# A change to a kernel

A Trainium2 kernel in raw Bass. Each change is traced through the code before it is run; then its result is given, and at the end why.

## The inputs

From the reference program:

~~~python
kernel_name = 'mk_adj_preln_d1_adj_r2_ddd8a1'
~~~

The reference program's inputs, by name, type and shape:

~~~text
x: float32 [64, 128, 128]
adj: float32 [64, 128, 128]
L0_gnn_w_se: float32 [3, 128]
L0_gnn_b_se: float32 [3]
L0_gnn_conv1_w: float32 [128, 128, 1]
L0_gnn_bn1_g: float32 [128]
L0_gnn_bn1_b: float32 [128]
L0_gnn_bn1_m: float32 [128]
L0_gnn_bn1_v: float32 [128]
L0_gnn_conv2_w: float32 [128, 128, 17]
L0_gnn_bn2_g: float32 [128]
L0_gnn_bn2_b: float32 [128]
L0_gnn_bn2_m: float32 [128]
L0_gnn_bn2_v: float32 [128]
L0_gnn_w_msg: float32 [128, 128]
L0_gnn_b_msg: float32 [128]
L0_gnn_w_ih: float32 [384, 256]
L0_gnn_b_ih: float32 [384]
L0_gnn_w_hh: float32 [384, 128]
L0_gnn_b_hh: float32 [384]
~~~

## The kernel

This version passes the check below. Parts that the changes do not touch are left out, as marked.

~~~python
from contextlib import ExitStack
import concourse.bass as bass
from concourse import mybir
F32 = mybir.dt.float32
F32R = mybir.dt.float32r
BF16 = mybir.dt.bfloat16
ALU = mybir.AluOpType
ACT = mybir.ActivationFunctionType
AX = mybir.AxisListType
EPS = 1e-5
GB = 4
QUAD = 32
def gnn_block(nc, x, adj, w_se, b_se, conv1_w, bn1_g, bn1_b, bn1_m, bn1_v, conv2_w, bn2_g, bn2_b, bn2_m, bn2_v,
              w_msg, b_msg, w_ih, b_ih, w_hh, b_hh, out):
    NB, N, D = x.shape
    NSE = w_se.shape[0]
    TAPS = conv2_w.shape[2]
    PB = 2 * GB
    NP = NB // PB
    GC = GB * N
    PC = PB * N
    MS = D + NSE + 1
    VN = N // 4
# ... lines 24 to 26 left out
    VC = 2 * VW
    ctx = ExitStack()
    with ctx:
        def sb(name, shape, dt=F32):
            return ctx.enter_context(nc.sbuf_tensor(name, shape, dt))
        def sem(name):
            return ctx.enter_context(nc.semaphore(name))
# ... lines 34 to 43 left out
        c1_nat = sb("c1_nat", [D, D])
        msg_nat = sb("msg_nat", [D, D])
        PHASE, C0, C1, S0, S1, CS = 0, 4, 5, 6, 7, 8
        SHIFTS4, SHIFTS5 = (-2, -1, 0, 1), (-2, -1, 0, 1, 2)
        PRODUCTS = {"g": (CS, -1, SHIFTS4, 0), "g0": (S1, -1, SHIFTS4, 0), "g1": (S0, 0, SHIFTS5, 1),
                    "a": (C0, -1, SHIFTS4, 0), "a0": (PHASE + 0, 0, SHIFTS5, 0), "a1": (PHASE + 2, 0, SHIFTS5, 1),
                    "b": (C1, -1, SHIFTS4, 0), "b0": (PHASE + 1, 0, SHIFTS5, 0), "b1": (PHASE + 3, 0, SHIFTS5, 1)}
        FIRST_MAT, CONV1, count = {}, 0, 1
# ... lines 52 to 54 left out
        HH = count
# ... lines 56 to 59 left out
        w_ms = sb("w_ms", [D, MS])
# ... lines 61 to 63 left out
        TAPW, FW, FDW, GDW = D * TAPS, 2 * 9 * D, 2 * 5 * D, 8 * D
# ... lines 65 to 69 left out
        f_nat = place[:, at["f_nat"]:at["f_nat"] + FW].rearrange("o (f j i) -> o f j i", f=2, i=D)
        f_d = place[:, at["f_d"]:at["f_d"] + FDW].rearrange("o (f j i) -> o f j i", f=2, i=D)
# ... lines 72 to 84 left out
        x_slots = [sb(f"x_slot{i}", [N, PB, D])[:, :, :] for i in range(2)]
# ... lines 86 to 92 left out
        sq_sum = sb("sq_sum", [N, PB])
        sq_mean = sb("sq_mean", [N, PB])
        neg_mean = sb("neg_mean", [N, PB])
        var_eps = sb("var_eps", [N, PB])
        rstd = sb("rstd", [N, PB])
# ... lines 98 to 103 stand in the diff
        a1_f = sb("a1_f", [D, 9, 2, VPAD * GB])
        a1_hi = sb("a1_hi", [D, 9, 2, VPAD * GB], F32R)
        a1_lo = sb("a1_lo", [D, 9, 2, VPAD * GB], F32R)
        ms_b = sb("ms_b", [N, PB, MS])
        s_sq = sb("s_sq", [N, PB, NSE])
# ... lines 109 to 120 left out
        bank = [ctx.enter_context(nc.psum_tensor(f"bank{k}", [128, GC], F32)) for k in range(8)]
        B_CA, B_CB, B_R, B_Z, B_HN, B_N, B_F0, B_F1 = range(8)
        B_F = (B_F0, B_F1)
        vecs_in, msgw_in, c1_in, c2_in, gruw_in, bias_in = (sem(n) for n in (
            "vecs_in", "msgw_in", "c1_in", "c2_in", "gruw_in", "bias_in"))
        vecs_in_pool = sem("vecs_in_pool")
        x_in = [[sem(f"x_in{i}_{k}") for k in range(2)] for i in range(4)]
        adj_in_sem = [sem(f"adj_in_sem{k}") for k in range(2)]
        out_done = [sem(f"out_done{k}") for k in range(2)]
        const_set, dve_const = sem("const_set"), sem("dve_const")
        vecT_done, vcol_ready, bn_rstd_ready, bn_chain = (sem(n) for n in (
            "vecT_done", "vcol_ready", "bn_rstd_ready", "bn_chain"))
        comb_g, comb_neg, comb_f, comb_copy, comb_d = (sem(n) for n in (
            "comb_g", "comb_neg", "comb_f", "comb_copy", "comb_d"))
        msgT_done, w_ms_ready = sem("msgT_done"), sem("w_ms_ready")
# ... lines 136 to 142 stand in the diff
        ssq_ready, emb_ready, part_ready, rest_ready, dist_in_ready = (sem(n) for n in (
            "ssq_ready", "emb_ready", "part_ready", "rest_ready", "dist_in_ready"))
        distT_done, dlT_ready, drT_ready, adjT_ready, dist_done = (sem(n) for n in (
            "distT_done", "dlT_ready", "drT_ready", "adjT_ready", "dist_done"))
        edge_ready, edgem_ready = sem("edge_ready"), sem("edgem_ready")
        nmp_done, nmphi_ready, nmplo_ready = sem("nmp_done"), sem("nmphi_ready"), sem("nmplo_ready")
        product_done = {n: sem(f"{n}_done") for n in ("g", "g1", "a", "a1", "b", "b1")}
        gs_ready, t_ready, h_added, a_added, b_added = (sem(n) for n in (
            "gs_ready", "t_ready", "h_added", "a_added", "b_added"))
        convf_ready, convhi_ready, convlo_ready = sem("convf_ready"), sem("convhi_ready"), sem("convlo_ready")
        gru_hn_done, gru_r_done, gru_z_done, gru_n_done = (sem(n) for n in (
            "gru_hn_done", "gru_r_done", "gru_z_done", "gru_n_done"))
        tr_ready, tz_ready, hhn_ready, hn_ready, npre_ready = (sem(n) for n in (
            "tr_ready", "tz_ready", "hhn_ready", "hn_ready", "npre_ready"))
        zh_ready, ngate_ready, zn_ready, gru_ready = (sem(n) for n in (
            "zh_ready", "ngate_ready", "zn_ready", "gru_ready"))
        outT_done, y_ready = sem("outT_done"), sem("y_ready")
        def wait(eng, s, value):
            if value > 0:
                eng.wait_ge(s, value)
        def half(k):
            return slice(k * GC, (k + 1) * GC)
        def x_count(s):
            return 64 * (s // 4 + 1)
        def column_parts(last):
# ... lines 168 to 173 stand in the diff
            return ap.unsqueeze(1).broadcast_to([128, 2, VC])
# ... lines 175 to 182 stand in the diff
        EMB = NSE + 1
        ONE_SLOT = len(PAIRS) * EMB
        DIST_OPS = 3 + 3 + 1
# ... lines 186 to 194 left out
        def _(sp):
            def load_x(s, k):
                src = x[s * PB + k * GB:s * PB + (k + 1) * GB].rearrange("b (v r) d -> r v b d", r=4)
                for r in range(4):
                    sp.dma_start(x_slots[s % 4][r * VN:(r + 1) * VN, k * GB:(k + 1) * GB, :], src[r]
                                 ).then_inc(x_in[s % 4][k], 16)
            def load_adj(s, k):
                src = adj[s * PB + k * GB:s * PB + (k + 1) * GB].rearrange("b (c r) m -> c b (r m)", r=4)
# ... lines 203 to 217 stand in the diff
            sp.dma_start(ih_nat, w_ih.rearrange("(a o) i -> o a i", a=3)).then_inc(gruw_in, 16)
            load_x(1, 0)
            load_x(1, 1)
# ... lines 221 to 228 stand in the diff
                if s + 2 < NP:
                    for k in range(2):
# ... lines 231 to 252 stand in the diff
            pool.memset(halves[:, :], -0.5).then_inc(const_set, 1)
            pool.wait_ge(const_set, 2)
            pool.affine_select(out=ident[:, :], in_=ident[:, :], compare_op=ALU.not_equal, fill=1.0, base=0,
# ... lines 256 to 261 left out
            def norm_rstd(i, graphs):
                pool.wait_ge(vareps_ready, i + 1)
                pool.tensor_tensor(rstd[:, graphs], var_eps[:, graphs], halves[:, graphs], ALU.pow
                                   ).then_inc(rstd_ready, 1)
                pool.wait_ge(rstd_ready, i + 1)
                pool.wait_ge(mean_ready, i + 1)
# ... lines 268 to 271 left out
            norm_rstd(0, slice(0, GB))
            norm_rstd(1, slice(GB, PB))
            pool.wait_ge(vcol_ready, 1)
            pool.tensor_scalar(bn_rstd[:, :], vcol[:, 3:8:4], EPS, None, ALU.add).then_inc(bn_rstd_ready, 1)
            pool.wait_ge(bn_rstd_ready, 1)
            pool.tensor_tensor(bn_rstd[:, :], bn_rstd[:, :], halves[:, 0:2], ALU.pow).then_inc(bn_rstd_ready, 1)
            pool.wait_ge(comb_f, 2)
            pool.wait_ge(comb_copy, 4)
            pool.tensor_tensor(f_d[:, 1, 0:4, :], f_nat[:, 1, 0:8:2, :], f_nat[:, 1, 1:8:2, :], ALU.subtract
                               ).then_inc(comb_d, 1)
            pool.wait_ge(comb_d, 3)
            pool.tensor_tensor(f_nat[:, 1, 2:9:2, :], f_nat[:, 1, 2:9:2, :], f_nat[:, 1, 1:8:2, :], ALU.subtract
                               ).then_inc(comb_d, 1)
            for t in range(1, NP):
# ... lines 286 to 293 stand in the diff
                act.dma_start(vecs[row:row + 1, :], src.rearrange("(a d) -> a d", a=1)).then_inc(vecs_in, 16)
            def weights_high(c):
                mats = chunks[c]
                act.wait_ge(wT_done, c + 1)
                act.activation(w_hi[:, mats[0]:mats[-1] + 1, :], bank[chunk_bank[c]][:, 0:len(mats) * D],
# ... lines 299 to 305 stand in the diff
                    act.activation(x_norm[:, b, :], x_slots[s % 4][:, b, :], ACT.Identity, bias=norm_bias[:, b:b + 1],
                                   scale=rstd[:, b:b + 1]).then_inc(xnorm_ready, 1)
            def tap_copies():
                act.wait_ge(c2_in, 16)
                act.activation(f_nat[:, 0, 0, :], taps_nat[:, 0, :], ACT.Copy).then_inc(comb_copy, 1)
                act.activation(f_nat[:, 1, 8, :], taps_nat[:, 16, :], ACT.Copy).then_inc(comb_copy, 1)
                act.activation(f_d[:, 1, 4, :], taps_nat[:, 16, :], ACT.Copy).then_inc(comb_copy, 1)
                act.activation(g_d[:, 4, :], taps_nat[:, 1, :], ACT.Copy, scale=-1.0).then_inc(comb_neg, 1)
            def last_tap_copy():
                act.wait_ge(comb_f, 1)
                act.activation(f_d[:, 0, 4, :], f_nat[:, 0, 8, :], ACT.Copy).then_inc(comb_copy, 1)
            def h_copies(t, k):
                p = t % 2
                act.wait_ge(hT_done, 2 * t + k + 1)
# ... lines 320 to 325 stand in the diff
                wait(act, sums_ready, 4 * t)
                act.activation(a1_f[:, 0:4, k, blocks(0, VN)],
                               bank[B_F[k]][:, :].rearrange("p (r w) -> p r w", r=4), ACT.Relu, bias=bn_shift[:, 0:1], scale=bn_scale[:, 0:1]).then_inc(a1f_ready, 1)
            def a1_high_sums(t):
                wait(act, product_done["b1"], t)
# ... lines 331 to 333 left out
            def a1_high_phases(t):
                act.wait_ge(a1f_ready, 2 * t + 2)
                wait(act, product_done["b1"], t)
                act.activation(a1_hi[:, 0:4, :, blocks(0, VN)], a1_f[:, 0:4, :, blocks(0, VN)], ACT.Copy
                               ).then_inc(a1hi_ready, 1)
# ... lines 339 to 341 left out
            def dist_sides_out(t):
# ... lines 343 to 351 left out
            def edges(t, k):
                act.wait_ge(dist_done, 2 * t + k + 1)
                wait(act, edgem_ready, 2 * t + k)
                act.activation(edge, bank[dist_banks(t)[k]][:, :], ACT.Exp).then_inc(edge_ready, 1)
            def nmp_high(t, k):
                act.wait_ge(nmp_done, 2 * t + k + 1)
                act.activation(nmp_hi[t % 2][:, half(k)], bank[B_F[k]][:, :], ACT.Copy).then_inc(nmphi_ready, 1)
# ... lines 359 to 368 left out
            def hh_n_half(s, k):
                act.wait_ge(gru_hn_done, 2 * s + k + 1)
                wait(act, hn_ready, 2 * s + k)
                act.activation(hh_n, bank[B_HN][:, :], ACT.Identity, bias=gru_b[:, 2:3], scale=0.5
                               ).then_inc(hhn_ready, 1)
            def gate_r(s, k, i=0, cols=slice(0, GC)):
                act.wait_ge(gru_r_done, 2 * s + k + 1 + i)
                wait(act, hn_ready, 2 * s + k)
                act.activation(t_r[:, cols], bank[R_BANKS[i]][:, cols], ACT.Tanh, bias=gru_b[:, 0:1], scale=0.5
                               ).then_inc(tr_ready, 1)
            def gate_z(s, k, i=0, cols=slice(0, GC)):
                act.wait_ge(gru_z_done, 2 * s + k + 1 + i)
                wait(act, zn_ready, 2 * s + k)
                act.activation(t_z[:, cols], bank[Z_BANKS[i]][:, cols], ACT.Tanh, bias=gru_b[:, 1:2], scale=0.5
                               ).then_inc(tz_ready, 1)
            def gate_n(s, k, i=0, cols=slice(0, GC)):
                act.wait_ge(npre_ready, 2 * s + k + 1 + i)
# ... lines 386 to 398 stand in the diff
                conv1_out(0, 1)
                weights_high(3)
                message_relu(0)
                act.wait_ge(dve_const, 2)
                a1_high_sums(0)
                a1_high_phases(0)
                weights_high(4)
# ... lines 406 to 419 stand in the diff
                weights_high(9)
                weights_high(10)
# ... lines 422 to 438 stand in the diff
                if s + 2 < NP:
                    x_normed(s + 2, 0)
                gate_n(s, 0)
                if s + 2 < NP:
                    x_normed(s + 2, 1)
                hh_n_half(s, 1)
            def iteration(s):
# ... lines 446 to 464 left out
                if ahead:
                    a1_high_sums(t)
                    a1_high_phases(t)
                hh_n_half(s, 0)
                if ahead:
# ... lines 470 to 478 stand in the diff
            gate_r(NP - 1, 1, *first)
            gate_z(NP - 1, 1, *first)
            gate_r(NP - 1, 1, *second)
            gate_n(NP - 1, 1, *first)
            gate_z(NP - 1, 1, *second)
            gate_n(NP - 1, 1, *second)
        @block.vector
        def _(dve):
            dve.memset(a1_f[:, :, :, 0:VOFF * GB], 0.0).then_inc(dve_const, 1)
            dve.memset(a1_f[:, :, :, (VOFF + VN) * GB:VPAD * GB], 0.0).then_inc(dve_const, 1)
# ... lines 489 to 491 left out
            dve.memset(w_ms[:, D + NSE:MS], 0.0).then_inc(dve_const, 1)
# ... lines 493 to 503 left out
            def x_moments(i, done, graphs):
                dve.wait_ge(stats_ready, done)
                wait(dve, xnorm_ready, done - graphs.stop)
                even, odd = stats[:, graphs, 1], stats[:, graphs, 4]
                dve.tensor_tensor(halves_sum[:, graphs], even, odd, ALU.add).then_inc(parts_ready, 1)
                dve.tensor_tensor(halves_diff[:, graphs], even, odd, ALU.subtract).then_inc(parts_ready, 1)
# ... lines 510 to 512 left out
                dve.tensor_tensor(diff_sq[:, graphs], halves_diff[:, graphs], halves_diff[:, graphs], ALU.mult
                                  ).then_inc(parts2_ready, 1)
                dve.tensor_scalar(sq_mean[:, graphs], sq_sum[:, graphs], 1.0 / D, EPS, ALU.mult, ALU.add
                                  ).then_inc(parts2_ready, 1)
                dve.tensor_scalar(neg_mean[:, graphs], halves_sum[:, graphs], -0.5, None, ALU.mult).then_inc(mean_ready, 1)
# ... lines 518 to 523 stand in the diff
                dve.wait_ge(hhi_ready, 2 * t + k + 1)
                dve.tensor_tensor(h_lo[p][:, half(k)], h_f[p][:, half(k)], h_hi[p][:, half(k)].bitcast(F32),
                                  ALU.subtract).then_inc(hlo_ready, 1)
            def phase_sums(t):
                dve.wait_ge(a1f_ready, 2 * t + 2)
                wait(dve, a1hi_ready, 2 * t)
                wait(dve, a1lo_ready, 2 * t)
# ... lines 531 to 540 left out
            def a1_low_sums(t):
                dve.wait_ge(a1hi_ready, 2 * t + 1)
                dve.tensor_tensor(a1_lo[:, 4:9, :, blocks(-1, VN)], a1_f[:, 4:9, :, blocks(-1, VN)],
                                  a1_hi[:, 4:9, :, blocks(-1, VN)].bitcast(F32), ALU.subtract).then_inc(a1lo_ready, 1)
            def a1_low_phases(t):
                dve.wait_ge(a1hi_ready, 2 * t + 2)
                dve.tensor_tensor(a1_lo[:, 0:4, :, blocks(0, VN)], a1_f[:, 0:4, :, blocks(0, VN)],
                                  a1_hi[:, 0:4, :, blocks(0, VN)].bitcast(F32), ALU.subtract).then_inc(a1lo_ready, 1)
            def messages(t):
# ... lines 550 to 556 left out
            def dist_sides(t):
# ... lines 558 to 589 left out
            def adj_transposed(t, k):
                dve.wait_ge(adj_in_sem[k], 16 * (N // QUAD) * (t + 1))
                wait(dve, edgem_ready, 2 * (t - 1) + k + 1)
                dve.transpose(adj_T[k][:, :].rearrange("m (b n) -> m b n", b=GB), adj_in[k][:, :, 3:3 + 4 * N:4]
                              ).then_inc(adjT_ready, 1)
            def masked_edges(t, k):
                dve.wait_ge(adjT_ready, 2 * t + k + 1)
                dve.wait_ge(edge_ready, 2 * t + k + 1)
                wait(dve, nmp_done, 2 * (t - 1) + k + 1)
                dve.tensor_tensor(edge_m[k][:, :], adj_T[k][:, :], edge, ALU.mult).then_inc(edgem_ready, 1)
            def nmp_low(t, k):
                dve.wait_ge(nmphi_ready, 2 * t + k + 1)
                dve.tensor_tensor(nmp_lo[t % 2][:, half(k)], bank[B_F[k]][:, :],
                                  nmp_hi[t % 2][:, half(k)].bitcast(F32), ALU.subtract).then_inc(nmplo_ready, 1)
            def both(ap):
                return ap.rearrange("p (q w) -> p q w", q=2)
            def common_part(s):
# ... lines 607 to 613 left out
            def residual(s, e):
                dve.wait_ge(t_ready, s + 1)
                wait(dve, convf_ready, 4 * (s - 1) + 2 * (e + 1))
                hs = h_f[s % 2][:, :].rearrange("p (k q e w) -> p e q k w", k=2, q=2, e=2)[:, e]
                sums, ts = (ap.rearrange("p (q k w) -> p q k w", q=2, k=2) for ap in (pre[e], t_sum))
                dve.tensor_tensor(sums, ts, hs, ALU.add).then_inc(h_added, 1)
            def parity_part(s, e):
                dve.wait_ge(product_done["ab"[e]], s + 1)
                dve.wait_ge(h_added, 2 * s + e + 1)
                dve.scalar_tensor_tensor(both(pre[e]), twice(bank[B_CA][:, 0:VC]), bn_scale[:, 1:2], both(pre[e]),
                                         ALU.mult, ALU.add).then_inc((a_added, b_added)[e], 1)
            def conv_out(s, e, k):
# ... lines 626 to 632 left out
                to = conv_f[:, half(k)].rearrange("p (q e w) -> p e q w", q=2, e=2)[:, e]
                product, rest = (ap.rearrange("p (q k w) -> p k q w", q=2, k=2)[:, k]
# ... lines 635 to 642 left out
            def n_hidden(s, k, i=0, cols=slice(0, GC)):
                dve.wait_ge(tr_ready, 2 * s + k + 1 + i)
                dve.wait_ge(hhn_ready, 2 * s + k + 1)
                wait(dve, gru_ready, 2 * s + k)
                dve.scalar_tensor_tensor(n_buf[:, cols], t_r[:, cols], 1.0, hh_n[:, cols], ALU.add, ALU.mult
                                         ).then_inc(hn_ready, 1)
            def n_argument(s, k, i=0, cols=slice(0, GC)):
                dve.wait_ge(gru_n_done, 2 * s + k + 1 + i)
                dve.wait_ge(hn_ready, 2 * s + k + 1 + i)
                dve.tensor_tensor(n_buf[:, cols], bank[N_BANKS[i]][:, cols], n_buf[:, cols], ALU.add
                                  ).then_inc(npre_ready, 1)
            def z_times_h(s, k, i=0, cols=slice(0, GC)):
                dve.wait_ge(tz_ready, 2 * s + k + 1 + i)
                wait(dve, outT_done, 2 * (s - 1) + k + 1)
                hs = h_f[s % 2][:, k * GC + cols.start:k * GC + cols.stop]
                dve.scalar_tensor_tensor(z_h[k][:, cols], t_z[:, cols], 1.0, hs, ALU.add, ALU.mult).then_inc(zh_ready, 1)
            def z_times_n(s, k, i=0, cols=slice(0, GC)):
                dve.wait_ge(ngate_ready, 2 * s + k + 1 + i)
                dve.scalar_tensor_tensor(n_buf[:, cols], t_z[:, cols], 1.0, n_buf[:, cols], ALU.subtract, ALU.mult
                                         ).then_inc(zn_ready, 1)
            def gates_out(s, k, i=0, cols=slice(0, GC)):
                dve.wait_ge(zh_ready, 2 * s + k + 1 + i)
                dve.wait_ge(zn_ready, 2 * s + k + 1 + i)
                dve.tensor_tensor(z_h[k][:, cols], z_h[k][:, cols], n_buf[:, cols], ALU.subtract).then_inc(gru_ready, 1)
            def result(s, k, src, i=0, cols=slice(0, GC)):
                graphs = slice(k * GB + cols.start // N, k * GB + cols.stop // N)
                dve.wait_ge(outT_done, 2 * s + k + 1 + i)
                xs = x_slots[s % 4][:, graphs, :]
                dve.scalar_tensor_tensor(xs, bank[src][:, cols].rearrange("p (b d) -> p b d", d=D), 0.5, xs, ALU.mult,
                                         ALU.add).then_inc(y_ready, 1)
            def weights_low(c):
                part = slice(chunks[c][0], chunks[c][-1] + 1)
                dve.wait_ge(w_hi_ready, c + 1)
                dve.tensor_tensor(w_lo[:, part, :],
                                  bank[chunk_bank[c]][:, 0:len(chunks[c]) * D].rearrange("p (m d) -> p m d", d=D),
                                  w_hi[:, part, :].bitcast(F32), ALU.subtract).then_inc(w_lo_ready, 1)
            def odd_differences(f):
                dve.wait_ge(c2_in, 16)
                even = taps_nat[:, 2 - 2 * f:17 - 2 * f:2, :]
                dve.tensor_tensor(f_nat[:, f, 1 - f:9 - f, :], even, taps_nat[:, 1:16:2, :], ALU.subtract
                                  ).then_inc(comb_f, 1)
            def first_differences():
                dve.tensor_tensor(g_d[:, 0:4, :], taps_nat[:, 3:16:4, :], taps_nat[:, 1:14:4, :], ALU.subtract
                                  ).then_inc(comb_g, 1)
                dve.tensor_tensor(g_d[:, 5:8, :], taps_nat[:, 3:12:4, :], taps_nat[:, 5:14:4, :], ALU.subtract
                                  ).then_inc(comb_g, 1)
            def second_differences():
                dve.wait_ge(comb_f, 1)
                dve.wait_ge(comb_copy, 4)
                dve.tensor_tensor(f_d[:, 0, 0:4, :], f_nat[:, 0, 0:8:2, :], f_nat[:, 0, 1:8:2, :], ALU.subtract
                                  ).then_inc(comb_d, 1)
                dve.wait_ge(comb_d, 1)
                dve.tensor_tensor(f_nat[:, 0, 2:9:2, :], f_nat[:, 0, 2:9:2, :], f_nat[:, 0, 1:8:2, :], ALU.subtract
                                  ).then_inc(comb_d, 1)
            def vector_columns():
                dve.wait_ge(vecT_done, 1)
                dve.tensor_copy(vcol[:, :], bank[B_Z][:, 0:NVEC]).then_inc(vcol_ready, 1)
                dve.wait_ge(vcol_ready, 1)
                dve.tensor_copy(w_ms[:, D:D + NSE], vcol[:, 14:NVEC]).then_inc(w_ms_ready, 1)
                dve.tensor_tensor(gru_s[:, :], vcol[:, 8:10], vcol[:, 11:13], ALU.add).then_inc(bn_chain, 1)
                dve.tensor_scalar(gru_b[:, 2:3], vcol[:, 13:14], 0.5, None, ALU.mult).then_inc(bn_chain, 1)
                dve.tensor_copy(gru_b[:, 3:4], vcol[:, 10:11]).then_inc(bn_chain, 1)
                dve.wait_ge(bn_chain, 3)
                dve.tensor_scalar(gru_b[:, 0:2], gru_s[:, :], 0.5, None, ALU.mult).then_inc(bn_chain, 1)
            def norm_columns():
                dve.wait_ge(bn_rstd_ready, 2)
                dve.tensor_tensor(bn_scale[:, :], vcol[:, 0:8:4], bn_rstd[:, :], ALU.mult).then_inc(bn_chain, 1)
                dve.wait_ge(bn_chain, 5)
                dve.tensor_tensor(bn_ms[:, :], vcol[:, 2:8:4], bn_scale[:, :], ALU.mult).then_inc(bn_chain, 1)
                dve.wait_ge(bn_chain, 6)
                dve.tensor_tensor(bn_shift[:, :], vcol[:, 1:8:4], bn_ms[:, :], ALU.subtract).then_inc(bn_chain, 1)
            def first_pair():
                x_stats(0, 0)
# ... lines 716 to 721 stand in the diff
                vector_columns()
                odd_differences(0)
                first_differences()
                norm_columns()
                second_differences()
                h_low(0, 0)
                weights_low(1)
                h_low(0, 1)
                weights_low(2)
                dve.wait_ge(bias_in, 32)
                dve.wait_ge(dve_const, DVE_CONSTS)
                messages(0)
                phase_sums(0)
                weights_low(3)
                dist_sides(0)
                a1_low_sums(0)
# ... lines 738 to 786 stand in the diff
                z_times_h(s, 0)
                z_times_n(s, 0)
                gates_out(s, 0)
            def iteration(s):
# ... lines 791 to 830 left out
                if ahead:
                    a1_low_sums(t)
                    a1_low_phases(t)
# ... lines 834 to 842 stand in the diff
            end = (NP - 1, 1)
            result(NP - 1, 0, END_OUT_BANKS[0])
            n_hidden(*end, *first)
            n_argument(*end, *first)
# ... lines 847 to 857 left out
        def _(pe):
# ... lines 859 to 864 left out
            def conv2_product(s, name, first=0, stop=5):
                kind, begin, shifts, side = PRODUCTS[name]
                order = sorted(shifts, key=abs)
                dst = bank[B_CA if len(name) == 1 else B_CB][:, side * VC:(side + 1) * VC]
                dst = dst.rearrange("p (k w) -> p k w", k=2)
# ... lines 870 to 894 left out
                for shift in order[first:stop]:
                    lo, hi = max(0, begin - shift), min(VN, VN - shift)
                    cols = blocks(lo + shift, hi + shift)
                    final = shift == order[-1]
# ... lines 899 to 906 stand in the diff
                for b in range(GB):
                    tr = pe.transpose(by_graph(bank[B_F[k]])[:, b], x_norm[:, k * GB + b, :], ident[:, :])
                tr.then_inc(hT_done, 1)
            def conv1(t, k):
# ... lines 911 to 935 stand in the diff
                pe.wait_ge(a1f_ready, 2 * t + 2)
                for k in range(2):
                    cols = slice(k * N // 2, (k + 1) * N // 2)
                    for side, dst in ((dist_l, B_F0), (dist_r, B_F1)):
# ... lines 940 to 965 left out
            def gru_products(s, k, between=None):
# ... lines 967 to 1027 left out
            def weight_transposes(c):
# ... lines 1029 to 1051 left out
            def split_done(count):
                pe.wait_ge(w_hi_ready, count)
                pe.wait_ge(w_lo_ready, count)
            def keep_warm(count):
                for _ in range(count):
                    pe.matmul(bank[B_CB][:, 0:128], ident[:, :], ident[:, :], start=True, stop=True)
            def distances_1():
                distances(1, 0)
                distances(1, 1)
            def aggregate_1():
                aggregate(1, 0)
                aggregate(1, 1)
            def first_pair():
                pe.wait_ge(const_set, 4)
                keep_warm(8)
                pe.wait_ge(msgw_in, 16)
                pe.transpose(bank[B_Z][:, D:2 * D], msg_nat[:, :], ident[:, :]).then_inc(msgT_done, 1)
                weight_transposes(0)
                pe.wait_ge(w_ms_ready, 1)
                pe.wait_ge(vecs_in, 16 * 8)
                pe.wait_ge(vecs_in_pool, 16 * 3)
                pe.transpose(bank[B_Z][:, 0:NVEC], vecs[:, :], ident[0:NVEC, 0:NVEC]).then_inc(vecT_done, 1)
                h_transposes(0, 0)
                keep_warm(2)
                h_transposes(0, 1)
                weight_transposes(1)
                weight_transposes(2)
                pe.wait_ge(w_ms_ready, 2)
                messages(0)
                split_done(1)
                conv1(0, 0)
                conv1(0, 1)
                weight_transposes(3)
                weight_transposes(4)
                keep_warm(8)
                dist_transposes(0)
                conv2_product(0, "g")
                weight_transposes(5)
                distances(0, 0)
                distances(0, 1)
                conv2_product(0, "g0")
                weight_transposes(6)
                conv2_product(0, "g1")
                aggregate(0, 0)
                aggregate(0, 1)
# ... lines 1097 to 1118 stand in the diff
                ahead = t < NP
                if ahead:
                    h_transposes(t, 0)
                    h_transposes(t, 1)
# ... lines 1123 to 1150 left out
                conv2_product(s, "b0")
                if ahead:
                    aggregate(t, 0)
                conv2_product(s, "b1")
                gru_products(s, 0, (lambda: aggregate(t, 1)) if ahead else None)
                gru_products(s, 1)
            first_pair()
            gru_products(0, 0, distances_1)
            gru_products(0, 1, aggregate_1)
            for s in range(1, NP):
                iteration(s)
            pe.wait_ge(convf_ready, 4 * NP)
            out_transposes(NP - 1, 0, END_OUT_BANKS[0])
            pe.wait_ge(hhn_ready, 2 * NP)
            pe.wait_ge(tr_ready, 2 * NP)
            out_transposes(NP - 1, 1, END_OUT_BANKS[1], range(GB // 2))
# ... lines 1167 to 1183 left out
~~~

## The check

Each version is built for the chip and then run in the instruction-level simulator with its race detector on. The run must end, and the outputs must be finite and agree with the reference within bounds. A version can fail by a data race, a semaphore race, a deadlock, NaN or inf, wrong values, a read of memory that it has not written, or a refusal by the build. The simulator fills memory that was never written with NaN and refuses most reads of bytes that still belong to an earlier tile.

## Change 1, to the kernel above

~~~diff
--- before.py
+++ after.py
@@ -98,6 +98,7 @@
         norm_bias = sb("norm_bias", [N, PB])
         x_norm = sb("x_norm", [N, PB, D])
         edge = x_norm[:, 0:GB, :].rearrange("n b d -> n (b d)")
+        h_g = [x_norm[:, k * GB:(k + 1) * GB, :].rearrange("n b d -> n (b d)") for k in range(2)]
         h_f = [sb(f"h_f{p}", [D, PC]) for p in range(2)]
         h_hi = [sb(f"h_hi{p}", [D, PC], F32R) for p in range(2)]
         h_lo = [sb(f"h_lo{p}", [D, PC], F32R) for p in range(2)]
@@ -136,7 +137,8 @@
         wT_done, w_hi_ready, w_lo_ready = sem("wT_done"), sem("w_hi_ready"), sem("w_lo_ready")
         stats_ready, parts_ready, parts2_ready, mean_ready, vareps_ready, rstd_ready, nbias_ready, xnorm_ready = (sem(n) for n in (
             "stats_ready", "parts_ready", "parts2_ready", "mean_ready", "vareps_ready", "rstd_ready", "nbias_ready", "xnorm_ready"))
-        hT_done, hf_ready, hhi_ready, hlo_ready = (sem(n) for n in ("hT_done", "hf_ready", "hhi_ready", "hlo_ready"))
+        hT_done, hf_ready, hhi_ready, hg_ready, hlo_ready = (sem(n) for n in (
+            "hT_done", "hf_ready", "hhi_ready", "hg_ready", "hlo_ready"))
         conv1_done, a1f_ready, sums_ready, a1hi_ready, a1lo_ready = (sem(n) for n in (
             "conv1_done", "a1f_ready", "sums_ready", "a1hi_ready", "a1lo_ready"))
         msg_done, msb_ready, msg_ready = sem("msg_done"), sem("msb_ready"), sem("msg_ready")
@@ -168,6 +170,8 @@
             if not last:
                 return [(0, slice(0, GC))]
             return [(i, slice(i * GC // 2, (i + 1) * GC // 2)) for i in range(2)]
+        def by_graph(ap):
+            return ap[:, :].rearrange("p (n b) -> p b n", b=GB)
         def blocks(first, last):
             return slice((VOFF + first) * GB, (VOFF + last) * GB)
         def twice(ap):
@@ -175,8 +179,10 @@
         chunks = [[CONV1]] + [list(range(k, min(k + GB, NMAT))) for k in range(1, NMAT, GB)]
         CHUNKS = len(chunks)
         chunk_bank = [(B_N, B_HN)[c % 2] for c in range(CHUNKS)]
+        def chunk_of(mat):
+            return (mat - 1) // GB + 1
         def chunks_for(product):
-            return (FIRST_MAT[product] + len(PRODUCTS[product][2]) - 1 + GB - 1) // GB + 1
+            return chunk_of(FIRST_MAT[product] + len(PRODUCTS[product][2]) - 1) + 1
         CHUNKS_G1 = chunks_for("g1")
         CHUNKS_CONV = chunks_for("b1")
         PAIRS = [(a, b) for a in range(3) for b in range(3 - a)]
@@ -203,15 +209,12 @@
                 for i in range(4):
                     sp.dma_start(adj_in[k][i * QUAD:(i + 1) * QUAD, :, 3 - i:3 - i + 4 * N], src
                                  ).then_inc(adj_in_sem[k], 16)
-            def store_y(s, k, graphs=slice(0, GB)):
-                to = slice(s * PB + k * GB + graphs.start, s * PB + k * GB + graphs.stop)
-                dst = out[to].rearrange("b (v r) d -> r v b d", r=4)
-                for r in range(4):
-                    sp.dma_start(dst[r], x_slots[s % 4][r * VN:(r + 1) * VN,
-                                                        k * GB + graphs.start:k * GB + graphs.stop, :]
-                                 ).then_inc(out_done[k], 16)
+            def store_y(s, b):
+                sp.dma_start(out[s * PB + b].rearrange("(v r) d -> r v d", r=4),
+                             x_slots[s % 4][:, b, :]).then_inc(out_done[b // GB], 16)
             load_x(0, 0)
-            load_x(0, 1)
+            sp.dma_start(c1_nat[:, :], conv1_w.rearrange("o i k -> o (i k)")).then_inc(c1_in, 16)
+            sp.dma_start(msg_nat[:, :], w_msg).then_inc(msgw_in, 16)
             load_adj(0, 0)
             load_adj(0, 1)
             sp.dma_start(hh_nat, w_hh.rearrange("(a o) i -> o a i", a=3)).then_inc(gruw_in, 16)
@@ -221,8 +224,8 @@
             for k in range(2):
                 sp.wait_ge(adjT_ready, k + 1)
                 load_adj(1, k)
-            sp.wait_ge(wT_done, CHUNKS)
-            for s in (2, 3):
+            for s, weights in ((2, chunk_of(HH + 2) + 1), (3, CHUNKS)):
+                sp.wait_ge(wT_done, weights)
                 for k in range(2):
                     load_x(s, k)
             def iteration(s):
@@ -231,22 +234,20 @@
                         sp.wait_ge(adjT_ready, 2 * (s + 1) + k + 1)
                         load_adj(s + 2, k)
                 if s > 0:
-                    for k in range(2):
-                        sp.wait_ge(y_ready, 2 * (s - 1) + k + 1)
-                        store_y(s - 1, k)
+                    for b in range(PB):
+                        sp.wait_ge(y_ready, 2 * (s - 1) + b // GB + 1)
+                        store_y(s - 1, b)
                 if s > 0 and s + 3 < NP:
                     for k in range(2):
                         sp.wait_ge(out_done[k], 64 * s)
                         load_x(s + 3, k)
             for s in range(NP):
                 iteration(s)
-            sp.wait_ge(y_ready, 2 * NP - 1)
-            store_y(NP - 1, 0)
-            for i, cols in column_parts(True):
-                sp.wait_ge(y_ready, 2 * NP + i)
-                store_y(NP - 1, 1, slice(cols.start // N, cols.stop // N))
+            for b in range(PB):
+                sp.wait_ge(y_ready, 2 * NP - 1 + b // GB + b // (PB - GB // 2))
+                store_y(NP - 1, b)
             sp.wait_ge(out_done[0], 64 * NP)
-            sp.wait_ge(out_done[1], 64 * (NP + 1))
+            sp.wait_ge(out_done[1], 64 * NP)
         @block.gpsimd
         def _(pool):
             pool.memset(ident[:, :], 0.0).then_inc(const_set, 1)
@@ -286,8 +287,9 @@
                 norm_rstd(t + 1, slice(0, PB))
         @block.scalar
         def _(act):
-            act.dma_start(c1_nat[:, :], conv1_w.rearrange("o i k -> o (i k)")).then_inc(c1_in, 16)
-            act.dma_start(msg_nat[:, :], w_msg).then_inc(msgw_in, 16)
+            second = x[GB:PB].rearrange("b (v r) d -> r v b d", r=4)
+            for r in range(4):
+                act.dma_start(x_slots[0][r * VN:(r + 1) * VN, GB:PB, :], second[r]).then_inc(x_in[0][1], 16)
             act.dma_start(c2_nat, conv2_w.rearrange("o i k -> o (i k)")).then_inc(c2_in, 16)
             act.dma_start(vecs[14:NVEC, :], w_se).then_inc(vecs_in, 16)
             for row, src in enumerate((bn1_g, bn1_b, bn1_m, bn1_v, bn2_g, bn2_b, bn2_m)):
@@ -299,7 +301,10 @@
                                ACT.Copy).then_inc(w_hi_ready, 1)
             def x_normed(s, k):
                 act.wait_ge(nbias_ready, (k if s == 0 else s + 1) + 1)
+                if s == 0:
+                    act.wait_ge(xnorm_ready, GB)
                 wait(act, hT_done, 2 * (s - 1) + k + 1)
+                wait(act, msg_done, 3 * s)
                 if k == 0:
                     wait(act, edgem_ready, 2 * s)
                 for b in range(k * GB, (k + 1) * GB):
@@ -320,6 +325,8 @@
                 wait(act, zh_ready, 2 * (t - 2) + k + 1)
                 act.activation(h_f[p][:, half(k)], bank[B_F[k]][:, :], ACT.Relu).then_inc(hf_ready, 1)
                 act.activation(h_hi[p][:, half(k)], bank[B_F[k]][:, :], ACT.Relu).then_inc(hhi_ready, 1)
+                act.activation(h_g[k].rearrange("p (b n) -> p b n", b=GB), by_graph(bank[B_F[k]]), ACT.Relu
+                               ).then_inc(hg_ready, 1)
             def conv1_out(t, k):
                 act.wait_ge(conv1_done, 2 * t + k + 1)
                 wait(act, a1lo_ready, 2 * t)
@@ -386,13 +393,12 @@
                 act.activation(n_buf[:, cols], n_buf[:, cols], ACT.Tanh, bias=gru_b[:, 3:4]).then_inc(ngate_ready, 1)
             def first_pair():
                 weights_high(0)
-                x_normed(0, 0)
-                tap_copies()
                 x_normed(0, 1)
                 h_copies(0, 0)
-                last_tap_copy()
+                tap_copies()
                 h_copies(0, 1)
                 weights_high(1)
+                last_tap_copy()
                 weights_high(2)
                 act.wait_ge(bn_chain, 7)
                 conv1_out(0, 0)
@@ -406,14 +412,14 @@
                 dist_sides_out(0)
                 g_scaled(0)
                 edges(0, 0)
+                weights_high(5)
                 edges(0, 1)
-                weights_high(5)
                 weights_high(6)
+                nmp_high(0, 0)
+                nmp_high(0, 1)
+                weights_high(7)
                 x_normed(1, 1)
                 x_normed(1, 0)
-                weights_high(7)
-                nmp_high(0, 0)
-                nmp_high(0, 1)
                 weights_high(8)
                 h_copies(1, 0)
                 h_copies(1, 1)
@@ -422,17 +428,25 @@
                 weights_high(11)
                 conv1_out(1, 0)
                 conv1_out(1, 1)
+                weights_high(12)
                 message_relu(1)
-                weights_high(12)
                 weights_high(13)
-                dist_sides_out(1)
                 conv_high(0, 0)
                 conv_high(0, 1)
                 a1_high_sums(1)
+                a1_high_phases(1)
+                dist_sides_out(1)
+                hh_n_half(0, 0)
                 edges(1, 0)
-                a1_high_phases(1)
-                hh_n_half(0, 0)
+                gate_r(0, 0)
                 edges(1, 1)
+                gate_z(0, 0)
+                x_normed(2, 1)
+                gate_n(0, 0)
+                nmp_high(1, 0)
+                nmp_high(1, 1)
+                x_normed(2, 0)
+                hh_n_half(0, 1)
             def gates(s):
                 gate_r(s, 0)
                 gate_z(s, 0)
@@ -470,9 +484,6 @@
                     nmp_high(t, 1)
                 gates(s)
             first_pair()
-            gates(0)
-            nmp_high(1, 0)
-            nmp_high(1, 1)
             for s in range(1, NP):
                 iteration(s)
             first, second = column_parts(True)
@@ -518,6 +529,12 @@
                 dve.wait_ge(parts2_ready, 2 * (i + 1))
                 dve.scalar_tensor_tensor(var_eps[:, graphs], diff_sq[:, graphs], 0.25, sq_mean[:, graphs], ALU.mult,
                                          ALU.add).then_inc(vareps_ready, 1)
+            def x_normed_first():
+                dve.wait_ge(rstd_ready, 1)
+                dve.wait_ge(mean_ready, 1)
+                for b in range(GB):
+                    dve.tensor_scalar(x_norm[:, b, :], x_slots[0][:, b, :], neg_mean[:, b:b + 1], rstd[:, b:b + 1],
+                                      ALU.add, ALU.mult).then_inc(xnorm_ready, 1)
             def h_low(t, k):
                 p = t % 2
                 dve.wait_ge(hf_ready, 2 * t + k + 1)
@@ -716,6 +733,7 @@
                 x_moments(0, GB, slice(0, GB))
                 x_stats(0, 1)
                 x_moments(1, PB, slice(GB, PB))
+                x_normed_first()
                 dve.wait_ge(msgT_done, 1)
                 dve.tensor_copy(w_ms[:, 0:D], bank[B_Z][:, D:2 * D]).then_inc(w_ms_ready, 1)
                 weights_low(0)
@@ -738,49 +756,56 @@
                 a1_low_phases(0)
                 weights_low(4)
                 adj_transposed(0, 0)
+                masked_edges(0, 0)
                 adj_transposed(0, 1)
-                masked_edges(0, 0)
-                odd_differences(1)
                 masked_edges(0, 1)
                 weights_low(5)
+                odd_differences(1)
                 x_stats(1, 0)
                 x_stats(1, 1)
                 x_moments(2, 2 * PB, slice(0, PB))
+                common_part(0)
                 weights_low(6)
-                common_part(0)
-                residual(0, 0)
-                residual(0, 1)
-                weights_low(7)
                 nmp_low(0, 0)
                 nmp_low(0, 1)
+                residual(0, 0)
+                weights_low(7)
                 parity_part(0, 0)
+                residual(0, 1)
                 weights_low(8)
+                conv_out(0, 0, 0)
+                conv_out(0, 0, 1)
+                weights_low(9)
                 h_low(1, 0)
                 h_low(1, 1)
-                weights_low(9)
+                weights_low(10)
+                parity_part(0, 1)
+                weights_low(11)
                 messages(1)
-                conv_out(0, 0, 0)
-                conv_out(0, 0, 1)
-                weights_low(10)
-                weights_low(11)
-                parity_part(0, 1)
-                dist_sides(1)
+                weights_low(12)
                 phase_sums(1)
-                weights_low(12)
-                weights_low(13)
-                adj_transposed(1, 0)
-                adj_transposed(1, 1)
                 conv_out(0, 1, 0)
                 conv_out(0, 1, 1)
+                weights_low(13)
                 conv_low(0, 0)
                 conv_low(0, 1)
+                dist_sides(1)
                 a1_low_sums(1)
-                masked_edges(1, 0)
                 a1_low_phases(1)
-                masked_edges(1, 1)
                 x_stats(2, 0)
                 x_stats(2, 1)
                 x_moments(3, 3 * PB, slice(0, PB))
+                adj_transposed(1, 0)
+                masked_edges(1, 0)
+                adj_transposed(1, 1)
+                masked_edges(1, 1)
+                n_hidden(0, 0)
+                n_argument(0, 0)
+                z_times_h(0, 0)
+                nmp_low(1, 0)
+                z_times_n(0, 0)
+                nmp_low(1, 1)
+                gates_out(0, 0)
             def gates(s):
                 n_hidden(s, 0)
                 n_argument(s, 0)
@@ -834,9 +859,6 @@
                     nmp_low(t, 1)
                 gates(s)
             first_pair()
-            gates(0)
-            nmp_low(1, 0)
-            nmp_low(1, 1)
             for s in range(1, NP):
                 iteration(s)
             first, second = column_parts(True)
@@ -899,8 +921,6 @@
                     split_product(dst[:, :, lo * GB:hi * GB], FIRST_MAT[name] + shifts.index(shift), a1_hi[:, kind, :, cols],
                                   a1_lo[:, kind, :, cols], shift == order[0], final,
                                   product_done.get(name) if final else None)
-            def by_graph(ap):
-                return ap[:, :].rearrange("p (n b) -> p b n", b=GB)
             def h_transposes(t, k):
                 pe.wait_ge(xnorm_ready, PB * t + GB * (k + 1))
                 wait(pe, nmplo_ready, 2 * (t - 1) + k + 1)
@@ -911,25 +931,22 @@
                 p = t % 2
                 pe.wait_ge(hhi_ready, 2 * t + k + 1)
                 pe.wait_ge(hlo_ready, 2 * t + k + 1)
+                pe.wait_ge(hg_ready, 2 * t + k + 1)
                 if t == 1 and k == 1:
                     pe.wait_ge(msb_ready, 3 * t + 1)
                 split_product(bank[B_F[k]][:, :], CONV1, h_hi[p][:, half(k)], h_lo[p][:, half(k)], True, True,
                               conv1_done)
             def messages(t):
-                p = t % 2
                 banks = msg_banks(t)
                 for c, (b0, b1) in enumerate(MSG_PARTS):
-                    pe.wait_ge(hf_ready, 2 * t + 1 + (c > 0))
-                    if t == 1 and c == 0:
-                        pe.wait_ge(hf_ready, 2 * t + 2)
-                        pe.wait_ge(hhi_ready, 2 * t + 2)
+                    pe.wait_ge(hg_ready, 2 * t + 1 + (c > 0 or t == 1))
                     if t == 1 and c > 0:
                         pe.wait_ge(edge_ready, 2)
                     if t > 1:
                         pe.wait_ge((hhn_ready, tr_ready, tz_ready)[c], 2 * (t - 1))
                     for b in range(b0, b1):
                         m = pe.matmul(bank[banks[c]][:, (b - b0) * MS:(b - b0 + 1) * MS],
-                                      by_graph(h_f[p][:, half(b // GB)])[:, b % GB], w_ms[:, :], start=True, stop=True)
+                                      h_g[b // GB][:, b % GB * N:(b % GB + 1) * N], w_ms[:, :], start=True, stop=True)
                     m.then_inc(msg_done, 1)
             def dist_transposes(t):
                 pe.wait_ge(dist_in_ready, DIST_OPS * (t + 1))
@@ -1097,22 +1114,22 @@
                 weight_transposes(7)
                 conv2_product(0, "a")
                 weight_transposes(8)
+                conv2_product(0, "a0")
+                weight_transposes(9)
                 h_transposes(1, 0)
                 h_transposes(1, 1)
-                conv2_product(0, "a0")
-                weight_transposes(9)
-                messages(1)
                 conv2_product(0, "a1")
                 weight_transposes(10)
+                messages(1)
+                weight_transposes(11)
+                conv2_product(0, "b")
                 conv1(1, 0)
                 conv1(1, 1)
-                weight_transposes(11)
-                conv2_product(0, "b")
                 weight_transposes(12)
                 conv2_product(0, "b0")
-                dist_transposes(1)
                 weight_transposes(13)
                 conv2_product(0, "b1")
+                dist_transposes(1)
                 split_done(CHUNKS)
             def iteration(s):
                 t = s + 1
~~~

### Trace

1. Hunks in order.
 - `h_g` is two views, `x_norm[:, k*GB:(k+1)*GB]`; `edge` is already a view of half 0.
 - New semaphore `hg_ready`; helpers `by_graph` (moved up) and `chunk_of`.
 - `store_y(s, b)`: one DMA per graph, 16 on `out_done[b // GB]`.
 - SP and ACT swap first loads: `c1_nat`, `msg_nat` to SP, `x_slots[0]` half 1 to ACT.
 - `load_x(2)` waits for `wT_done` at `chunk_of(HH + 2) + 1`.
 - ACT: `x_normed` gains `xnorm_ready` (s = 0) and `msg_done` waits; `h_copies` writes `h_g`; `first_pair` is reordered and absorbs `gates(0)`.
 - DVE: `x_normed_first`; `first_pair` reordered.
 - PE: `conv1` waits `hg_ready`; `messages` reads `h_g`; `first_pair` reordered.

2. `chunks_for`: old (m + 3)//4 + 1 with m the last matrix; new (m - 1)//4 + 1 + 1, which is the same number. The helper changes no count.

3. `store_y`. Source `x_slots[s % 4][:, b, :]` is [128, 128]; destination "(v r) d -> r v d" is [4, 32, 128]. Order: r*32 + v is the partition, the same as the old `r * VN` rows. Are unequal shapes accepted? The Trainium skill's DMA page chooses k as a divisor of both sides' slowest dims, and mentions sides split differently, so the sides need not share a shape; the builder's own test is not printed. Count per half: 4 graphs x 16 = 64 per s, which agrees with `64 * s` and the final `64 * NP`. The last waits: b = 0..3 gives 2NP-1, b = 4, 5 gives 2NP, b = 6, 7 gives 2NP+1, matching `result`'s increments.

4. Loads. ACT adds 4 x 16 = 64 on `x_in[0][1]`, the `x_count(0)` value. The next increment there is `load_x(4, 1)`, which waits `out_done`, far behind the first use. `load_x(2)` into a slot that may overlay `place`: the layout lines are left out, so nothing is concluded there.

5. `x_normed_first` on DVE. It reads `rstd[:, 0:4]` after `rstd_ready` 1 (Pool's first increment), `neg_mean` after `mean_ready` 1, and computes (x + neg_mean) * rstd, the normalisation. Operands are SBUF, start partition 0, fp32 scalars: legal. It gives `xnorm_ready` 4. ACT's `x_normed(0, 1)` waits `act.wait_ge(xnorm_ready, GB)` before adding 4 more, so the increments of two engines are ordered. `h_transposes(0, 0)` wants 4 and `h_transposes(0, 1)` wants 8: half 0 comes first and half 1 second. That agrees for t = 0.

6. `h_g` lifetime. `h_copies(t, k)` writes half k after `hT_done` 2t+k+1, so the transposes have read x_norm. `messages(t)` waits `hg_ready`. `edges(t, 0)` overwrites half 0 after `dist_done`, produced on PE after `dist_transposes`, itself behind `messages` through `dist_in_ready`. `x_normed(s, k)` waits `msg_done` 3*s, all three parts of messages(s-1). The aliasing alone holds.

7. Early deadlock? DVE's `second_differences` needs `comb_copy` 4, from `last_tap_copy`, now behind `weights_high(1)`. That needs `weight_transposes(1)`, which PE issues after `h_transposes(0, 1)`; those need `xnorm_ready` 8. DVE has by then issued `first_differences`, and ACT `tap_copies`. Chunk 1 is product "g"; its exact inputs are in left-out lines, but no printed wait makes a cycle. Later, `odd_differences(1)` follows `weights_low(5)`, whose `weights_high(5)` sits between `edges(0, 0)` and `edges(0, 1)`; `weight_transposes(5)` is before the distances on PE. That advances.

8. Now the second pair's normalisation. ACT runs `weights_high(6)`, `nmp_high(0, 0)`, `nmp_high(0, 1)`, `weights_high(7)`, `x_normed(1, 1)`, `x_normed(1, 0)`, `weights_high(8)`. Half 1 is written first: `xnorm_ready` goes 8 to 12 on graphs 4..7, then 12 to 16 on graphs 0..3. PE's `h_transposes(1, 0)` waits `pe.wait_ge(xnorm_ready, PB * t + GB * (k + 1))` = 12 and `nmplo_ready` 1, then reads `x_norm[:, 0..3, :]`. The 12 is met when half 1 is done, not half 0.

9. Does something else order it? Before the change `nmp_high(0, 0)` stood after `x_normed(1, 0)` on ACT, so `nmplo_ready` 1 (through `nmphi_ready` 1 and `nmp_low(0, 0)`) implied that half 0 was written. That edge is gone: `nmp_high(0, 0)` now precedes both `x_normed` calls.

10. Other edges into PE before that transpose: "a", `weight_transposes(8)`, "a0", `weight_transposes(9)`. Chunk 9 shares its bank with chunk 7 (`(B_N, B_HN)[c % 2]`), so reuse calls for `w_lo_ready` 8, that is `weights_low(7)` and `weights_high(7)`, which ACT issues before `x_normed(1, 1)`. "a0" is counted from the shift lists: 1 + 4 + 4 + 5 + 4 = 18, through 22, chunk 6, so `w_hi_ready` 7. The bodies of `weight_transposes` and the wait in `conv2_product` are left out, but the first ACT weight work after `x_normed(1, 0)` is `weights_high(8)`, and nothing seen on PE before the transpose needs it. `x_moments(2)` and Pool's `norm_rstd(2)` precede the normalisation and give no edge from its end.

11. By hand: ACT writes graph 7, `xnorm_ready` = 12; PE, if done with `weight_transposes(9)`, transposes graph 0 while ACT is only starting to write graph 0. Those bytes hold `edge` of pair 0. Read and write of `x_norm[:, 0:4, :]` have no path between them. `hT_done` wait in `x_normed(1, 0)` is for value 1, the earlier transpose, and orders nothing here.

12. The third pair has the same shape: `x_normed(2, 1)`, `gate_n`, `nmp_high(1, *)`, `x_normed(2, 0)`, against `h_transposes(2, 0)` waiting for 20 and `nmplo_ready` 3. Half 1 alone gives 20, and `nmp_high(1, 0)` is again before half 0. Whether `gru_products(0, 1)` waits on something later is in left-out lines.

13. Weighing. Counts, aliasing of `h_g` and the stores close. The fault met first is the PE read of `x_norm` half 0 for t = 1, whose wait of 12 is satisfied by half 1 and whose former cover through `nmplo_ready` was moved away. A detector that follows semaphore order should report it even when timing is kind; stale values are the lesser outcome. The forecast is a data race between ACT's `x_normed(1, 0)` and PE's `h_transposes(1, 0)`.

Verdict before the run: it fails with a data race (chance of passing: 10 in 100).

### Result

The version failed with a data race.

~~~text
RaceCondition: Single-core race (core 0)
READ(x_norm) without proper synchronization with prior op WRITE(x_norm) which is Activation instruction #56, but this READ is only synchronized with Activation instructions through #55.
Prior Instruction I-496 : ACT Activation wait:S[edgem_ready]>=2 out=[dt.float32@x_norm_set:[[1024, 128], [1, 128]]] in=[dt.float32@x_slot1_set:[[1024, 128], [1, 128]], dt.float32@norm_bias_set:[[8, 128], [1, 1]], dt.float32@rstd_set:[[8, 128], [1, 1]], 0] func=ActivationFunctionType.Identity  update:S[xnorm_ready]++1
Current Instruction I-2786 :  PE Matmult wait:S[nmplo_ready]>=1 out=[dt.float32@bank6_set:[[512, 128], [4, 128]]] in=[dt.float32@ident_set:[[128, 128], [1, 128]], dt.float32@x_norm_set:[[1024, 128], [1, 128]]] start_tensor_calc=True stop_tensor_calc=True is_transpose=True tile_size=(128, 128) tile_position=(0, 0) 
~~~

## Trying a fix

Steps 8, 9 and 11 found it. Activation #56 carries `edgem_ready` >= 2 and reads `x_slot1`: graph 0 of `x_normed(1, 0)`. PE I-2786, waiting for `nmplo_ready` 1, is `h_transposes(1, 0)`. For step 12's pair too, PE must await both halves.

~~~diff
--- before.py
+++ after.py
@@ -923,5 +923,5 @@
                                   product_done.get(name) if final else None)
             def h_transposes(t, k):
-                pe.wait_ge(xnorm_ready, PB * t + GB * (k + 1))
+                pe.wait_ge(xnorm_ready, PB * t + (PB if t in (1, 2) else GB * (k + 1)))
                 wait(pe, nmplo_ready, 2 * (t - 1) + k + 1)
                 for b in range(GB):
~~~

Values 16 and 24 include both halves of pairs 1 and 2; the other pairs normalise half 0 first and keep their counts. The printed ACT work before `x_normed(1, 0)` and `x_normed(2, 0)` needs only PE work issued before the waiting transposes, so no new cycle appears. The remaining risk is a later fault, hidden until now, in the reordered gates, the bank reuse or the earlier `load_x(2)`, whose supporting lines are partly left out. Chance of passing: 73 in 100.

The patched version passed the check.

The run confirms that 16 closes the reported race and that the reordered program ends with right values in the simulator; it was not run on a chip. The patch cures the fault: half 0 is written last, so no overlap that was safe is given up. The 24 for pair 2 was not tested alone. Calling `x_normed(1, 0)` and `x_normed(2, 0)` before their half 1 calls would, by the printed counts, mend the same fault on ACT; that version was not run.

## Why change 1 failed

The deciding rule comes from the code: a count does not say which half was written. The starting kernel had the same inverted order and the same wait, but `nmp_high(0, 0)` followed `x_normed(1, 0)` on ACT, so the `nmplo_ready` wait covered half 0. The engines run independently, as the Trainium skill's architecture page states, so a chip could transpose old bytes (not run).

The trace in hindsight. Steps 8, 9 and 11 decided it, and they hold.

Step 10 rested partly on the left-out bodies of `weight_transposes` and `conv2_product`; the first result settles that they gave no cover. Step 12's possible second fault was neither confirmed nor ruled out, because the first stopped the run; the patched version cannot have it, since its wait there is 24. Step 3's doubt over unequal DMA shapes is settled for the build and the simulator: the patched version keeps `store_y` as changed and passed.

To carry over. When one semaphore counts the halves of a buffer and a change reorders the producer, check which half each count stands for, and whether a moved instruction on the producer's engine was what covered the other half.
